# A change to a kernel

A Trainium2 kernel in Tile for eight cores. Each change is traced through the code before it is run; then its result is given, and at the end why.

## The inputs

From the reference program:

~~~python
kernel_name = 'mk_cond_resid_d2_seqx_r2_cde14d'
~~~

The reference program's inputs, by name, type and shape, before any split over the cores:

~~~text
x: bfloat16 [8, 1024, 512]
cond_1024: bfloat16 [8, 512]
L0_cond_base_layer: bfloat16 [512, 512]
L0_cond_w1: bfloat16 [512, 512]
L0_cond_b1: bfloat16 [512]
L0_cond_w2: bfloat16 [512, 8192]
L0_cond_b2: bfloat16 [8192]
L0_cond_ln_g: bfloat16 [512]
L0_cond_ln_b: bfloat16 [512]
L1_cond_weight: bfloat16 [512, 512]
~~~

## The kernel

This version passes the check below.

~~~python
import numpy as np
import concourse.bass as bass
from concourse import mybir
from concourse.masks import make_identity
from concourse.libnrt import (
    PhysicalAddress,
    get_dma_mask_from_physical,
    logical_to_physical_core_id,
)
BF = mybir.dt.bfloat16
F32 = mybir.dt.float32
ALU = mybir.AluOpType
ACTF = mybir.ActivationFunctionType
ET = mybir.EngineType
CORES = ("core_a", "core_b", "hbm")
QUADS = ("core_a", "core_b")
def input_shard_spec():
    return {
        "x": (CORES, None, None),
        "L0_cond_w1": (None, QUADS),
        "L0_cond_b1": (QUADS,),
        "L0_cond_w2": (QUADS, "hbm"),
        "L0_cond_b2": ("hbm",),
    }
def _route(src_logical, dst_logical):
    src = logical_to_physical_core_id(src_logical)
    dst = logical_to_physical_core_id(dst_logical)
    pa = PhysicalAddress.from_phys(dst)
    return pa.rid, pa.pnc, get_dma_mask_from_physical(src, dst)
NT = 8
ENGINES = {ET.PE, ET.DVE, ET.Activation, ET.SP, ET.Pool}
RING = 12
LATE = (3, 6, 7)
FIRST = [((1, 2), 0, 256), ((1, 2), 256, 512)] + [(r, 0, 512) for r in ((4, 5), (6, 7), (3,))]
OTHER = [(r, 0, 512) for r in ((1, 2), (4, 5), (3,), (6, 7))]
GROUPS = [FIRST] + [OTHER] * (NT - 1)
def _pieces(rank, mask, c0, c1):
    cols = [(c0, c1)] if rank in LATE else [(c, c + 256) for c in range(c0, c1, 256)]
    parts = max(1, 32 * (c1 - c0) // 512 // (bin(mask).count("1") * len(cols)))
    n = 128 // parts
    return [(slice(p * n, p * n + n), slice(a, b)) for a, b in cols for p in range(parts)]
def kernel(tc, ins, outs):
    nc = tc.nc
    x, cond = ins["x"], ins["cond_1024"]
    base, W = ins["L0_cond_base_layer"], ins["L1_cond_weight"]
    w1, b1, w2, b2 = (ins["L0_cond_" + k] for k in ("w1", "b1", "w2", "b2"))
    ln_g, ln_b = ins["L0_cond_ln_g"], ins["L0_cond_ln_b"]
    out = outs[0]
    with (
        tc.sbuf_pool(name="sb", bufs=1) as sb,
        tc.psum_pool(name="ps", bufs=1) as ps,
    ):
        def psum(tag, shape, dt=F32, bufs=2):
            return ps.tile(shape, dt, name=tag, tag=tag, bufs=bufs)
        def T(name, shape, dt=BF):
            return sb.tile(shape, dt, name=name)
        recv = T("recv", [128, 8, 32])
        got = [T(f"got{g}", [128, 7, 512]) for g in range(NT)]
        osb = [T(f"osb{g}", [128, 512]) for g in range(NT)]
        ident = T("ident", [128, 128])
        c8 = T("c8", [8, 512])
        g4 = T("g4", [128, 4])
        b4 = T("b4", [128, 4])
        w1s = T("w1s", [128, 4, 128])
        b1s = T("b1s", [128, 1])
        b2s = T("b2s", [4, 1024])
        w2s = [T(f"w2s{t}", [128, 1024])[:, :] for t in range(4)]
        ws2 = [T(f"ws{k}", [128, 2, 512]) for k in range(2)]
        ws = [ws2[t // 2][:, t % 2, :] for t in range(4)]
        bs = [T(f"bs{k}", [128, 4, 256]) for k in range(2)]
        xs = [T(f"xs{k}", [128, 512]) for k in range(NT)]
        def xtile(tt):
            return xs[tt][:]
        with tc.collective(
            replica_groups=[list(range(8))], shared_outs=[recv[:], got[0][:], got[1][:]], sems=RING
        ) as cc, tc.manual_schedule(engines=ENGINES):
            warm = T("warm", [128, 512])
            nc.vector.memset(warm[:], 0.0)
            pid = nc.vector.partition_id()
            xv = x[0, :, :].rearrange("(p t) d -> p t d", t=8)
            bv = base[:, :].rearrange("(t p) o -> p t o", t=4)
            Wv = W[:, :].rearrange("(t p) o -> p t o", t=4)
            nc.scalar.preload_act_table(ACTF.Sqrt)
            nc.sync.dma_start(out=ws2[0][:], in_=Wv[:, 0:2, :])
            nc.sync.dma_start(out=c8[:], in_=cond[:, :])
            nc.sync.dma_start(out=w1s[:], in_=w1[:, :].rearrange("(p c) n -> p c n", c=4))
            nc.gpsimd.dma_start(out=b2s[:], in_=b2[:].rearrange("(t f) -> t f", t=4))
            for t in range(4):
                nc.sync.dma_start(out=w2s[t], in_=w2[:, 1024 * t : 1024 * t + 1024])
                if t == 0:
                    nc.sync.dma_start(out=g4[:], in_=ln_g[:].rearrange("(p c) -> p c", c=4))
                if t == 1:
                    nc.sync.dma_start(out=b4[:], in_=ln_b[:].rearrange("(p c) -> p c", c=4))
            for t in (2, 3):
                nc.sync.dma_start(out=ws2[1][:, t - 2 : t - 1, :], in_=Wv[:, t : t + 1, :])
            nc.sync.dma_start(out=xs[0][:], in_=xv[:, 0, :])
            for k in range(2):
                for i in range(0, 4, 2):
                    j = i + 2
                    nc.sync.dma_start(out=bs[k][:, i:j, :], in_=bv[:, i:j, 256 * k : 256 * k + 256])
            mean1 = T("mean1", [128, 128])
            nc.vector.memset(mean1[:], 1.0 / 512)
            eps5 = T("eps5", [128, 1], F32)
            nc.vector.memset(eps5[:], 1e-5)
            one8 = T("one8", [8, 128])
            nc.vector.memset(one8[:], 1.0)
            eps8 = T("eps8", [128, 1], F32)
            nc.vector.memset(eps8[:], 1e-8)
            make_identity(nc, ident[:])
            nc.gpsimd.dma_start(out=b1s[:], in_=b1[:].unsqueeze(1))
            pwm = psum("out", [128, 512])
            def keep_warm(n, cols=512):
                for _ in range(n):
                    nc.tensor.matmul(pwm[:, 0:cols], warm[:, 0:128], warm[:, 0:cols], start=True, stop=True)
            pct = psum("tr", [128, 4, 8], BF)
            for c in range(4):
                nc.tensor.transpose(pct[:, c, :], c8[:, c::4], ident[0:8, 0:8])
            cT = T("cT", [128, 4, 8])
            nc.scalar.copy(cT[:], pct[:])
            wsq = T("wsq", [128, 4, 512])
            nc.scalar.activation(wsq[:, 0, :], ws[0], ACTF.Square)
            zr = T("zr", [128, NT, 128])
            uT = T("uT", [128, 4, 128])
            nc.gpsimd.tensor_tensor(wsq[:, 1, :], ws[1], ws[1], ALU.mult)
            nc.gpsimd.memset(uT[:], 0.0)
            nc.gpsimd.memset(zr[:], 0.0)
            st = T("st", [8, 6], F32)
            nc.vector.bn_stats(st[:], c8[:])
            mv = T("mv", [8, 2], F32)
            nc.vector.bn_aggr(mv[:], st[:])
            std = T("std", [8, 1], F32)
            nc.scalar.activation(std[:], mv[:, 1:2], ACTF.Sqrt, bias=eps5[0:8, :], scale=1.0)
            nc.scalar.preload_act_table(ACTF.Gelu)
            pm = psum("ms", [128, 8])
            for c in range(4):
                nc.tensor.matmul(pm[:], mean1[:], cT[:, c, :], start=c == 0, stop=c == 3)
            pco = psum("tr", [128, 4, 8], BF)
            for t in range(4):
                nc.tensor.transpose(pco[:, t, :], c8[:, t * 128 : t * 128 + 128], ident[0:8, 0:8])
            ysc = T("ysc", [128, 4], F32)
            nc.vector.tensor_scalar(
                ysc[:], pco[:, :, bass.ds(pid, 1)].rearrange("p t o -> p (t o)"),
                float(1.0 / np.sqrt(np.float32(512))), None, ALU.mult,
            )
            rstd = T("rstd", [8, 1], F32)
            nc.vector.reciprocal(rstd[:], std[:])
            ctr = T("ctr", [128, 4, 8])
            nc.vector.tensor_tensor(
                ctr[:], cT[:], pm[:].unsqueeze(1).to_broadcast([128, 4, 8]), ALU.subtract
            )
            rdiag = T("rdiag", [8, 8])
            nc.vector.tensor_scalar(rdiag[:], ident[0:8, 0:8], rstd[:], None, ALU.mult)
            aeT = T("aeT", [128, 4, 8])
            nc.vector.tensor_tensor(aeT[:], ctr[:], g4[:].unsqueeze(2).to_broadcast([128, 4, 8]), ALU.mult)
            ys2 = T("ys2", [128, 4])
            nc.vector.tensor_tensor(ys2[:], ysc[:], ysc[:], ALU.mult)
            pb2 = psum("ms", [128, 8, 4], BF)
            for r in range(8):
                nc.tensor.transpose(pb2[:, r, :], b2s[:, r::8], ident[0:4, 0:4])
            pr = psum("ms", [128, 8])
            nc.tensor.matmul(pr[:], one8[:], rdiag[:], start=True, stop=True)
            rbc = T("rbc", [128, 8], F32)
            nc.vector.tensor_copy(rbc[:], pr[:])
            ph = psum("y0", [128, 8], bufs=1)
            for c in range(4):
                nc.tensor.matmul(ph[:], w1s[:, c, :], aeT[:, c, :], start=c == 0, stop=c == 3)
            pq = psum("y1", [128, 1], bufs=1)
            for c in range(4):
                nc.tensor.matmul(pq[:], w1s[:, c, :], b4[:, c : c + 1], start=c == 0, stop=c == 3)
            hp = T("hp", [128, 8], F32)
            nc.vector.tensor_tensor(hp[:], ph[:], rbc[:], ALU.mult)
            b1f = T("b1f", [128, 1], F32)
            nc.vector.tensor_tensor(b1f[:], pq[:], b1s[:], ALU.add)
            b2q = T("b2q", [128, 4, 8], F32)
            nc.vector.tensor_scalar(b2q[:].rearrange("p t r -> p r t"), pb2[:], 0.25, None, ALU.mult)
            pd = psum("out", [128, 4])
            def norms(t):
                for ob in range(4):
                    nc.tensor.matmul(
                        pd[:, ob : ob + 1], wsq[:, t, ob * 128 : ob * 128 + 128], ys2[:, t : t + 1],
                        start=t == 0 and ob == 0, stop=t == 3 and ob == 3,
                    )
            norms(0)
            norms(1)
            keep_warm(1, 512)
            hT = T("hT", [128, 8])
            nc.scalar.activation(hT[:], hp[:], ACTF.Gelu, bias=b1f[:], scale=1.0)
            nc.scalar.preload_act_table(ACTF.Sqrt)
            N = [T(f"N{t}", [128, 512]) for t in range(4)]
            def scale(t):
                nc.vector.tensor_scalar(N[t][:], ws[t], ysc[:, t : t + 1], None, ALU.mult)
            scale(0)
            send = T("send", [128, 8, 4, 8])
            dbc = T("dbc", [128, 512])
            def factors(t):
                pw = psum(*(("ms", [128, 8, 8, 8]), ("y0", [128, 8, 8, 8], F32, 1), ("y1", [128, 8, 8, 8], F32, 1))[t % 3])
                for r in range(8):
                    nc.tensor.matmul(
                        pw[:, r, :, :], w2s[t][:, r::8],
                        hT[:].unsqueeze(1).to_broadcast([128, 8, 8]), start=True, stop=True,
                    )
                return pw
            def pack(pw, t):
                nc.vector.tensor_tensor(
                    send[:, :, t, :],
                    pw[:, :, 0, :].rearrange("p r b -> p b r"),
                    b2q[:, t, :].unsqueeze(1).to_broadcast([128, 8, 8]),
                    ALU.add,
                )
            pw = factors(0)
            pack(pw, 0)
            pw = factors(1)
            pack(pw, 1)
            scale(1)
            pw = factors(2)
            nc.scalar.activation(wsq[:, 2, :], ws[2], ACTF.Square)
            nc.vector.tensor_tensor(wsq[:, 3, :], ws[3], ws[3], ALU.mult)
            pack(pw, 2)
            pw = factors(3)
            pack(pw, 3)
            scale(2)
            nc.gpsimd.tensor_copy(xs[1][0:1, 0:1], send[0:1, 0, 2, 7:8])
            inc = cc.remote_dma_broadcast_einops(
                recv[:], send[:].rearrange("p b t r -> p b (t r)"),
                remote_sem=cc.sems[0], rearrange="R P S F -> S P R F",
            )
            cc.wait_inc(cc.sems[0], inc, acquire=[recv[:]])
            for k in range(1, NT):
                nc.sync.dma_start(out=xs[k][:], in_=xv[:, k, :])
            xT = [T(f"xT{tt}", [128, 4, 128]) for tt in range(NT)]
            yT = [[T(f"yT{tt}_{k}", [128, 2, 128]) for k in range(2)] for tt in range(NT)]
            zT = [T(f"zT{tt}", [128, 128]) for tt in range(NT)]
            U = T("U", [128, 512])
            rv = recv[:].rearrange("p (q h) (t r) -> p h t q r", h=2, r=8)
            def transpose_x(tt, evacuate=True):
                pt = psum("tr", [128, 4, 128], BF)
                for it in range(4):
                    nc.tensor.transpose(pt[:, it, :], xtile(tt)[:, it * 128 : it * 128 + 128], ident[:])
                if evacuate:
                    nc.scalar.copy(xT[tt][:], pt[:])
                return pt
            def base0(tt, k, ts=range(2), py=None, its=range(4)):
                py = py or psum(f"y{k}", [128, 2, 128], bufs=1)
                for t in ts:
                    for it in its:
                        nc.tensor.matmul(
                            py[:, t, :], bs[k][:, it, t * 128 : t * 128 + 128], xT[tt][:, it, :],
                            start=it == 0, stop=it == 3,
                        )
                return py
            def evac0(tt, k, py):
                nc.vector.scalar_tensor_tensor(
                    yT[tt][k][:], xT[tt][:, 2 * k : 2 * k + 2, :], 2.0, py[:], ALU.mult, ALU.add
                )
            def z_mm(tt):
                pz = psum("ms", [128, 4, 8])
                for it in range(4):
                    nc.tensor.matmul(pz[:], xT[tt][:, it, :], rv[:, 0, it], start=it == 0, stop=it == 3)
                return pz
            def z_sum(tt, pz):
                with nc.allow_low_precision("z is a bf16 matmul operand"):
                    nc.vector.tensor_reduce(
                        zr[:, tt, 0:8], pz[:].rearrange("p q r -> p r q"), mybir.AxisListType.X, ALU.add
                    )
            def z_t(tt, copy=nc.scalar.copy):
                pt = psum("ms", [128, 128], BF)
                nc.tensor.transpose(pt[:], zr[:, tt, :], ident[:])
                copy(zT[tt][:], pt[:])
            PARTS = [(0, 256), (256, 384), (384, 512)]
            def out_banks():
                pa, pb = (psum("out", [128, 256]) for _ in range(2))
                return pa[:], pb[:, 0:128], psum("y1", [128, 128], bufs=1)[:]
            def layer1(tt, k, po, ts):
                for t in ts:
                    nc.tensor.matmul(
                        po[k], yT[tt][t // 2][:, t % 2, :], N[t][:, slice(*PARTS[k])], start=t == 0, stop=False
                    )
            def close1(tt, k, po):
                o = slice(*PARTS[k])
                nc.tensor.matmul(po[k], zT[tt][:], U[:, o], start=False, stop=True)
                nc.vector.tensor_tensor(osb[tt][:, o], po[k], dbc[:, o], ALU.mult)
            pt0 = [psum("tr", [128, 2, 128], BF) for _ in range(2)]
            for it in range(4):
                nc.tensor.transpose(pt0[it // 2][:, it % 2, :], xtile(0)[:, it * 128 : it * 128 + 128], ident[:])
            keep_warm(1, 64)
            nc.scalar.copy(xT[0][:, 0:2, :], pt0[0][:])
            nc.vector.tensor_copy(xT[0][:, 2:4, :], pt0[1][:])
            scale(3)
            norms(2)
            norms(3)
            di = T("di", [128, 4], F32)
            nc.scalar.activation(di[:], pd[:], ACTF.Sqrt, bias=eps8[:], scale=1.0)
            dd = T("dd", [128, 4])
            with nc.allow_low_precision("d is a bf16 matmul operand"):
                nc.vector.reciprocal(dd[:], di[:])
            diag = [T(f"diag{t}", [128, 128]) for t in (1, 2, 3)]
            for t in (1, 2):
                nc.scalar.mul(diag[t - 1][:], ident[:], di[:, t : t + 1])
            nc.gpsimd.tensor_scalar(diag[2][:], ident[:], di[:, 3:4], None, ALU.mult)
            def add_diag(t):
                o = slice(t * 128, t * 128 + 128)
                nc.vector.tensor_tensor(N[t][:, o], N[t][:, o], diag[t - 1][:], ALU.add)
            nc.vector.scalar_tensor_tensor(N[0][:, 0:128], ident[:], di[:, 0:1], N[0][:, 0:128], ALU.mult, ALU.add)
            add_diag(1)
            py = base0(0, 0)
            evac0(0, 0, py)
            py = base0(0, 1, (0,), its=(0, 1))
            pdb = psum("tr", [128, 512])
            for ob in range(4):
                nc.tensor.matmul(
                    pdb[:, ob * 128 : ob * 128 + 128], dd[:, ob : ob + 1].to_broadcast([128, 128]), ident[:],
                    start=True, stop=True,
                )
            nc.scalar.copy(dbc[:], pdb[:])
            for t in (2, 3):
                add_diag(t)
            def u_mm(k, tag):
                pu = psum(tag, [128, 2, 4, 8], bufs=1 if tag == "y0" else 2)
                for t in (2, 3, 0, 1) if k == 0 else range(4):
                    for ob in range(2):
                        c = 256 * k + 128 * ob
                        nc.tensor.matmul(
                            pu[:, ob, :, :], N[t][:, c : c + 128], rv[:, 1, t],
                            start=t == 2 * (1 - k) and ob == 0, stop=t == 3 - 2 * (1 - k) and ob == 1,
                        )
                return pu
            def u_sum(k, pu):
                with nc.allow_low_precision("U is a bf16 matmul operand"):
                    nc.vector.tensor_reduce(
                        uT[:, 2 * k : 2 * k + 2, 0:8], pu[:].rearrange("p b q r -> p b r q"),
                        mybir.AxisListType.X, ALU.add,
                    )
            def u_t(k, tag):
                pt = psum(tag, [128, 2, 128], BF)
                for ob in range(2):
                    nc.tensor.transpose(pt[:, ob, :], uT[:, 2 * k + ob, :], ident[:])
                nc.vector.tensor_copy(U[:, 256 * k : 256 * k + 256], pt[:].rearrange("p a b -> p (a b)"))
            base0(0, 1, (0,), py, its=(2, 3))
            pz = z_mm(0)
            pu0 = u_mm(0, "ms")
            base0(0, 1, (1,), py)
            u_sum(0, pu0)
            z_sum(0, pz)
            evac0(0, 1, py)
            po = out_banks()
            layer1(0, 0, po, (0, 1))
            pu1 = u_mm(1, "y0")
            u_sum(1, pu1)
            u_t(0, "tr")
            z_t(0)
            transpose_x(1)
            u_t(1, "ms")
            layer1(0, 0, po, (2, 3))
            close1(0, 0, po)
            for k in (1, 2):
                layer1(0, k, po, range(4))
                close1(0, k, po)
            for tt in range(NT):
                if tt:
                    po = out_banks()
                    layer1(tt, 0, po, (0, 1))
                    layer1(tt, 1, po, (0, 1))
                    for k in range(3):
                        layer1(tt, k, po, range(4) if k == 2 else (2, 3))
                        close1(tt, k, po)
                    if tt + 1 < NT:
                        z_sum(tt + 1, z_mm(tt + 1))
                if tt + 1 < NT:
                    for k in range(2):
                        evac0(tt + 1, k, base0(tt + 1, k))
                        if k == 0 and tt == 0:
                            z_sum(tt + 1, z_mm(tt + 1))
                    if tt:
                        z_t(tt + 1)
                if tt + 2 < NT:
                    transpose_x(tt + 2)
                if tt == 0:
                    z_t(1, nc.vector.tensor_copy)
            pause = T("pause", [128, 128])
            ov = out[:, :, :].rearrange("b (p t) d -> p b t d", t=8)
            def gather(rows, cc, sems):
                for arm in tc.SwitchCoreId([ET.Pool, ET.SP], n=128):
                    rank = arm.logical % 8
                    root = arm.logical - rank
                    rid, pnc, mask = _route(arm.logical, root)
                    if rank == 0:
                        cc.wait_entry_barrier(synchronizes=[])
                    sent, sources = 0, []
                    groups = [(g, *grp) for g in rows for grp in GROUPS[g]]
                    for sem, (g, ranks, c0, c1) in zip(sems[1:], groups):
                        if rank == 0:
                            if g == 0 and c0 == 0 and ranks[0] == 1:
                                nc.sync.dma_start(out=ov[:, 0, 0, :], in_=osb[0][:])
                            if ranks[-1] == (7 if g else 3) and g + 1 < NT:
                                nc.sync.dma_start(out=ov[:, 0, g + 1, :], in_=osb[g + 1][:])
                            s = got[g][:, ranks[0] - 1 : ranks[-1], c0:c1]
                            masks = {r: _route(root + r, root)[2] for r in ranks}
                            k = sum(bin(m).count("1") * len(_pieces(r, m, c0, c1)) for r, m in masks.items())
                            cc.wait_inc(sem, k, acquire=[s])
                            nc.sync.dma_start(out=ov[:, ranks[0] : ranks[-1] + 1, g, c0:c1], in_=s)
                        elif rank in ranks:
                            if rank in LATE:
                                nc.gpsimd.tensor_copy(pause[:], osb[g][:, 384:512])
                                if g < 2 and (rank == 3) == (g == 0):
                                    nc.gpsimd.tensor_copy(osb[g][0:1, 511:512], pause[0:1, 127:128])
                            for p, o in _pieces(rank, mask, c0, c1):
                                cc.remote_dma(
                                    got[g][p, rank - 1, o], osb[g][p, o], remote_sem=sem, local_sem=sems[0],
                                    pid=pnc, routing_id=rid, dma_engine_mask=mask,
                                )
                                sent += bin(mask).count("1")
                                sources.append(osb[g][p, o])
                    if rank:
                        cc.wait_inc(
                            sems[0], sent, acquire_for_writing=sources, block_collective=rows[-1] == NT - 1
                        )
            gather([0, 1], cc, [cc.sems[n] for n in (11, 1, 2, 3, 4, 5, 6, 7, 8, 9)])
        for n, rows in enumerate([[g] for g in range(2, NT - 2)] + [[NT - 2, NT - 1]]):
            with tc.collective(
                replica_groups=[list(range(8))], shared_outs=[got[g][:] for g in rows],
                sems=1 + sum(len(GROUPS[g]) for g in rows), stream=f"rows{n % 2}", alternate_barrier_sems=True,
            ) as cc, tc.manual_schedule(engines=ENGINES):
                gather(rows, cc, [cc.sems[-1], *cc.sems[:-1]])
~~~

## The check

Each version is built for the chip and then run in the instruction-level simulator with its race detector on. The run must end, and the outputs must be finite and agree with the reference within bounds. A version can fail by a data race, a semaphore race, a deadlock, NaN or inf, wrong values, a read of memory that it has not written, or a refusal by the build. The simulator fills memory that was never written with NaN and refuses most reads of bytes that still belong to an earlier tile. Tile gives a tile its slot at its first write; tiles of one tag take their slots in the order in which the code first writes them, while other ready work may be reordered; a deadlock over slots is found when the kernel is built. The race detector takes semaphore waits and drains, with what follows from them, as order. Queue order serves between TensorE's matmuls and transposes, except in the row-tile case below; on another engine it does not order a compute instruction's write after an earlier compute instruction's read, whatever the distance. It also counts as data races, when nothing orders them, two engines on one PSUM bank and 32-partition quadrant, reads included; two matmuls from different row tiles of one tiling mode into one bank and quadrant; and two Pool instructions in which different Q7 cores both read or both write the same 16 partitions, the cores being counted from each operand's start partition. A wait on an engine's compute instruction covers its earlier compute instructions. Most reads of SBUF or PSUM bytes last written under another tensor's name are refused, padding included.

## Change 1, to the kernel above

~~~diff
--- before.py
+++ after.py
@@ -414,7 +414,7 @@
                         cc.wait_inc(
                             sems[0], sent, acquire_for_writing=sources, block_collective=rows[-1] == NT - 1
                         )
-            gather([0, 1], cc, [cc.sems[n] for n in (11, 1, 2, 3, 4, 5, 6, 7, 8, 9)])
+            gather([0, 1], cc, [cc.sems[n] for n in (7, 10, 11, 0, 1, 2, 3, 4, 5, 6)])
         for n, rows in enumerate([[g] for g in range(2, NT - 2)] + [[NT - 2, NT - 1]]):
             with tc.collective(
                 replica_groups=[list(range(8))], shared_outs=[got[g][:] for g in rows],
~~~

### Trace

1. The diff has one hunk. It alters only the semaphore list of the first `gather` call, `(11, 1, 2, ..., 9)` becoming `(7, 10, 11, 0, 1, 2, 3, 4, 5, 6)`. The local completion semaphore goes from index 11 to 7, and the nine group semaphores from 1..9 to 10, 11, 0, 1..6. Buffers `got[0]`, `got[1]` and `osb` keep their shapes and slices; no PSUM bank or pool tag is touched.

2. Bounds and length. `sems=RING` with `RING = 12` gives indices 0 to 11, and the list uses 0..7, 10 and 11. `GROUPS[0]` is `FIRST` with 5 entries and `GROUPS[1]` is `OTHER` with 4, so `zip(sems[1:], groups)` pairs nine with nine. No group is dropped.

3. The pairs by hand. Trip 1: sem 10 with (g0, ranks 1 and 2, columns 0:256). Trip 2: sem 11 with (g0, 1 and 2, 256:512). Trip 3: sem 0 with (g0, ranks 4 and 5, 0:512). Trip 4: sem 1 with (g0, 6 and 7). Trip 5: sem 2 with (g0, 3). Trips 6 to 9: sems 3, 4, 5, 6 with the g1 groups. All nine are distinct from each other and from 7.

4. Is index 7 safe as the local semaphore? Senders pass `local_sem=sems[0]` and finish with `cc.wait_inc(sems[0], sent, ...)`. Inside `gather`, `sems[0]` is now `cc.sems[7]`. No group in the new list carries 7, and rank 0 neither sends rows nor waits on it. Only a core's own sends meet that wait, so this place closes.

5. Are the counts of the waits still right? For rank 1 in trip 1, `_pieces` has one column range and `32 * 256 // 512 = 16`, so an m-bit mask gives 16 // m parts; sender and receiver both form mask bits times pieces from the same function. For rank 4 in trip 3 there are two column ranges, again evaluated alike at both ends. The index change does not enter these formulas.

6. Who else uses index 0? The exchange before the main computation has `remote_sem=cc.sems[0]` in `cc.remote_dma_broadcast_einops`, followed by `cc.wait_inc(cc.sems[0], inc, acquire=[recv[:]])` on every core. In trip 3, ranks 4 and 5 now issue `cc.remote_dma(got[g][p, rank - 1, o], ..., remote_sem=sem, ...)` with that same index at rank 0. Thus on rank 0 one semaphore takes broadcast arrivals and row arrivals from ranks 4 and 5. On ranks 1 to 7 it still takes no row arrivals.

7. Can the row increments reach rank 0 before its broadcast wait is over? Rank 4 sends row 0 after its `osb[0]` is written, which needs `U` and `zT[0]`, and those need rank 4's own `recv`. That proves every core's part reached rank 4. It does not prove that every part reached rank 0: say rank 6's part to rank 0 is late. Rank 0's passing of the wait is announced to nobody before trip 3.

8. Does some line close that gap? `cc.wait_entry_barrier(synchronizes=[])` stands under `if rank == 0`, later in rank 0's code, and is named an entry barrier; no printed line makes rank 4 or 5 wait for rank 0's broadcast wait. The `pause` copies serve only `LATE` ranks 3, 6 and 7, locally. Rank 0's later wait in trip 3 constrains rank 0, not the senders. The suspicion stands.

9. What follows on the machine? The Trainium skill's DMA page warns that when two DMAs in flight share a semaphore, early completions of one can fill the other's count while bytes are still stale. Here rank 0's `inc` can be filled partly by rows of ranks 4 and 5, releasing reads of `recv` that lack rank 6's part. Even on a schedule where the broadcast lands first, nothing orders the row increments after that wait.

10. Remaining places: indices 10 and 11 have no other printed use in this collective, and 1 to 6 have none outside `gather`. The later collectives take their own `cc.sems`, which this hunk does not alter.

11. Ranking. Counts add up in the end, so a hang is not forced, and values are right in a favourable timing. The missing order between the increments from ranks 4 and 5 and rank 0's first wait on index 0 exists on every schedule. The forecast is a semaphore race.

Verdict before the run: it fails with a semaphore race (chance of passing: 6 in 100).

### Result

The version failed with a semaphore race.

~~~text
concourse.bass_interp.WorkerRaceCondition: Worker process crashed during simulation: 1 (exit code 1)
Worker 1 raised bass_rust.SemaphoreRace: core 5 (I-903) increments semaphore 101:collective_0_88 from 16 to 24 and is ordered neither after PE (I-6397)'s wait for it >= 16 nor after core 6 (I-318) (incremented it to 2), core 4 (I-318) (incremented it to 4), core 7 (I-318) (incremented it to 6), core 2 (I-318) (incremented it to 8), core 5 (I-318) (incremented it to 10), core 1 (I-318) (incremented it to 12), core 0 (I-318) (incremented it to 14), core 3 (I-318) (incremented it to 16), which that wait counted: on hardware it may land first and be what that wait saw instead.
~~~

## Trying a fix

Steps 6 and 7 found it. Core 5's trip-3 row sends raise index 0 from 16 to 24, while PE's wait for 16 counts eight broadcast pushes of 2. The group needs an index unused elsewhere in this collective; 8 is free and within RING.

~~~diff
--- before.py
+++ after.py
@@ -415,5 +415,5 @@
                             sems[0], sent, acquire_for_writing=sources, block_collective=rows[-1] == NT - 1
                         )
-            gather([0, 1], cc, [cc.sems[n] for n in (7, 10, 11, 0, 1, 2, 3, 4, 5, 6)])
+            gather([0, 1], cc, [cc.sems[n] for n in (7, 10, 11, 8, 1, 2, 3, 4, 5, 6)])
         for n, rows in enumerate([[g] for g in range(2, NT - 2)] + [[NT - 2, NT - 1]]):
             with tc.collective(
~~~

Index 0 then carries only the 16 broadcast increments, so no row arrival can stand in for a missing part. The list still has ten distinct indices below 12, one local and nine for groups, with every count unchanged. The remaining risk is a hidden use of index 8, 10 or 11, or a second race that the first report masked. No printed line suggests either, so a pass is likely. Chance of passing: 93 in 100.

The patched version passed the check.

The run confirms that moving the trip-3 group from index 0 to index 8 removes the reported race, and no second fault showed; the patched version was not run on a chip. The patch cures the fault: core 0's row arrivals no longer share the broadcast's semaphore, and no order is added. It gives up one entry of the permuted list; the other nine stay as changed. No other place needs mending.

## Why change 1 failed

The deciding rule, from the message: an increment that a wait did not count must be ordered after that wait, or after the increments that it counted. Before the change the groups used indices 1 to 9 and the local completions 11, so index 0 served the broadcast alone.

On a chip, core 0's PE could read `recv` before a late factor part landed, if a row send overtook it. Harm is possible, though it needs that delay.

The trace in hindsight. The forecast was right. Steps 6 to 8 decided it and hold in substance: semaphore 0 is named twice, and the arrival at core 4 or 5 proves nothing about core 0's. Two statements speak loosely of `cc.wait_inc`. Step 7: "Rank 0's passing of the wait is announced to nobody before trip 3" calls it one wait that core 0 passes; this `cc.wait_inc` executes nothing by itself, and each reader of `recv` waits. Step 8: "Rank 0's later wait in trip 3 constrains rank 0" has the same slip; it holds later uses of the acquired slice. The pairing of step 3 and the 16 // m of step 5 recount correctly.

To carry over. When semaphore indices of a collective are permuted, check each new index against every other use of it in that collective. A shared index is safe where each increment that a wait does not count is ordered after that wait or after the increments that it counted; a sender's own arrival shows neither for the receiver.
